# A change to a kernel

A Trainium2 kernel in raw Bass. Each change is traced through the code before it is run; then its result is given, and at the end why.

## The inputs

From the reference program:

~~~python
kernel_name = 'mk_adaln_d1_jaxref_r8_5e3a0b'
~~~

The reference program's inputs, by name, type and shape:

~~~text
L0_attn_x: float32 [4, 1024, 128]
L0_attn_W_q: float32 [128, 128]
L0_attn_W_k: float32 [128, 128]
L0_attn_W_v: float32 [128, 128]
L0_attn_W_o: float32 [128, 128]
L0_ffn_sg: float32 [352, 128]
L0_ffn_su: float32 [352, 128]
L0_ffn_sd: float32 [128, 352]
L0_ffn_rg: float32 [7, 352, 128]
L0_ffn_ru: float32 [7, 352, 128]
L0_ffn_rd: float32 [7, 128, 352]
L0_ffn_wr: float32 [7, 128]
L0_ffn_rb: float32 [7]
L0_c: float32 [4, 128]
L0_wmod: float32 [128, 768]
~~~

## The kernel

This version passes the check below. Parts that the changes do not touch are left out, as marked.

~~~python
from contextlib import ExitStack
import numpy as np
import concourse.bass as bass
from concourse import mybir
F32 = mybir.dt.float32
BF16 = mybir.dt.bfloat16
F32R = mybir.dt.float32r
ALU = mybir.AluOpType
ACT = mybir.ActivationFunctionType
AX = mybir.AxisListType
B, S, D = 4, 1024, 128
NH, DK = 16, 8
HQ = 4
NG = NH // HQ
NQ = B * NG
T = 128
TB = S // T
NT = B * TB
CH = 512
NP = 3
KR = NP * NP * DK
KM = KR + NP
VW = 32
NE, NI = 7, 352
EX = NE + 1
IC = [(0, 128), (128, 128), (256, 96)]
EPS = 1e-5
SCALE = float(DK) ** -0.5
LOW = -3.0e38
CG = CH // T
STEPS = [(c, k, max(0, k - CG * c) * T) for c in range(S // CH) for k in range(CG * (c + 1))]
NS = len(STEPS)
PIECES = []
for _h in range(HQ):
# ... lines 35 to 41 left out
NM = len(PIECES)
EARLY = NM // HQ
SLOTS = 3
STEP_COST, PIECE_COST = 60, 120
SHIFT_SLOT = (NS - 3) * SLOTS
RING = 3
# ... lines 48 to 52 left out
    slots, total = [], 0
    for s, (_, _, q0) in enumerate(STEPS):
# ... lines 55 to 57 left out
    scale = total / sum(PIECE_COST + x[3] for x in PIECES)
    plan, at = [], 0
    for kind, off, p in pieces + late:
        slot = next((s for end, s in slots if at < end), NS * SLOTS - 1)
# ... lines 62 to 71 left out
        out += [x for x in plan if x[0] == s]
    return out
def adaln_block(nc, x_d, wq_d, wk_d, wv_d, wo_d, sw_g_d, sw_u_d, sw_d_d, wr_d, rb_d, c_d, wmod_d,
                cos_d, sin_d, eye_d, tri_d, out_d):
    KPART = [0, 1, 2, 0, 1]
    qs_d = nc.dram_tensor("q_parts_scratch", [NQ, NP, DK * HQ, S], BF16, kind="Internal").ap()
    ks_d = nc.dram_tensor("k_parts_scratch", [NQ, len(KPART), DK * HQ, S], BF16, kind="Internal").ap()
    ctx = ExitStack()
    with ctx:
        def sb(name, shape, dt=F32, at=None):
            return (at or ctx).enter_context(nc.sbuf_tensor(name, shape, dt))
        def sem(name):
            return ctx.enter_context(nc.semaphore(name))
        xs = sb("xs", [T, NT, D])
        eye = sb("eye", [128, 128])
        wo = sb("wo", [D, D])
        gate_a = sb("gate_a", [128, B, D])
        gate_b = sb("gate_b", [128, B, D])
        mod1 = sb("mod1", [D, 2, B])
        mod2 = sb("mod2", [D, 2, B])
        xn = sb("xn", [T, NT, D])
        o_all = xn[:].rearrange("p t d -> p (t d)").rearrange("p (n k e) -> p n k e", n=NQ, k=TB)
# ... lines 94 to 98 left out
        rb = sb("rb", [128, NE])
        wr = sb("wr", [D, NE])
# ... lines 101 to 106 left out
        tri = sb("tri", [T, CH], at=att)
# ... lines 108 to 115 left out
        wq = sb("wq", [D, 2, D], at=pre)
        wk = sb("wk", [D, 2, D], at=pre)
        wv = sb("wv", [D, D], at=pre)
# ... lines 119 to 121 left out
        wmod = sb("wmod", [D, 6, D], at=pre)
        mag = sb("mag", [128, 2, B * D], at=pre)
        cos = sb("cos", [128, S], at=pre)
        sin = sb("sin", [128, S], at=pre)
# ... lines 126 to 130 left out
        moe = ctx
        h2_hi = sb("h2_hi", [D, NT * T], F32R, at=moe)
        h2_lo = sb("h2_lo", [D, NT * T], F32R, at=moe)
        w_raw = sb("w_raw", [D, 2, 2, NI], at=moe)
        w_hi = sb("w_hi", [D, EX, 2, NI], F32R, at=moe)
        w_lo = sb("w_lo", [D, EX, 2, NI], F32R, at=moe)
        wd = sb("wd", [128, EX, len(IC), D], at=moe)
        o_tile = sb("o_tile", [T, NT, D], at=moe)
        oT = sb("oT", [D, 2, CH], at=moe)
        att_o = sb("att_o", [T, 2, CH], at=moe)
        logit = sb("logit", [T, NT, NE], at=moe)
        prob = sb("prob", [T, NT, NE], at=moe)
        rank = sb("rank", [T, NT, NE], at=moe)
        beats = sb("beats", [T, NT, NE], at=moe)
        rsum = sb("rsum", [T, NT], at=moe)
        route = sb("route", [T, NT, NE], at=moe)
        sg = sb("sg", [128, 3, CH], at=moe)
        hid = sb("hid", [128, 2, len(IC), CH], at=moe)
        acc = sb("acc", [T, 2, CG, D], at=moe)
        ps = ctx.enter_context(nc.psum_tensor("ps", [128, 8, CH], F32))
        s_in0 = sem("s_in0")
        s_in = sem("s_in")
        s_x = [sem(f"s_x_row{b}") for b in range(B)]
        s_link = sem("s_link")
# ... lines 155 to 161 left out
        s_seen_act, s_seen_pool, s_seen_dve = sem("s_seen_act"), sem("s_seen_pool"), sem("s_seen_dve")
# ... lines 163 to 200 left out
        s_lg_free = sem("s_lg_free")
# ... lines 202 to 206 left out
        s_wlo = sem("s_wlo")
        s_wd = sem("s_wd")
        s_gu = sem("s_gu")
        s_silu = sem("s_silu")
        s_hid = sem("s_hid")
        s_dn = sem("s_dn")
        s_dn_free = sem("s_dn_free")
        s_res = sem("s_res")
        s_out = sem("s_out")
        block = ctx.enter_context(nc.Block())
        def quad(i, r):
            return 3 * i + r
        def third(i, r):
            return i + r // 3
        FULL = ring_plan(True, True, True)
        FIRST = ring_plan(False, True, True)
        PRE = [("max", 0, p) for p in range(NM)] + [("shift", 0, None)] + [("max", 1, p) for p in range(EARLY)]
# ... lines 224 to 226 left out
        RL = len(FULL)
# ... lines 228 to 249 left out
                    body(i, r)
            for r in (1, 2, 3):
                body(4, r)
        @block.sync
        def _(sp):
            for dst, src in ((c_t[:], c_d), (wmod[:], wmod_d.rearrange("k (j f) -> k j f", j=6)),
                             (eye[:], eye_d)):
                sp.dma_start(dst, src).then_inc(s_in0, 16)
            xv = x_d.rearrange("(t p) d -> p t d", p=T)
            for b in range(B):
                sp.dma_start(xs[:, b * TB:(b + 1) * TB, :], xv[:, b * TB:(b + 1) * TB, :]).then_inc(s_x[b], 16)
            for dst, src in ((wq[:], wq_d.rearrange("j k m -> k j m")), (wk[:], wk_d.rearrange("j k m -> k j m")),
                             (wv[:], wv_d), (cos[:], cos_d), (sin[:], sin_d), (wo[:], wo_d), (tri[:], tri_d),
                             (wr[:], wr_d), (rb[:], rb_d[0:1, :].to_broadcast((128, NE)))):
                sp.dma_start(dst, src).then_inc(s_in, 16)
            with sp.Fori(0, B) as b:
                for u in range(2):
                    for w, (scr, kept) in enumerate(((qs_d, range(NP)), (ks_d, KPART))):
                        sp.wait_ge(s_parts, (b * 2 + u) * 2 + w + 1)
                        for slot, p in enumerate(kept):
                            dst = scr[bass.ds(b * NG, NG), slot, :, u * CH:(u + 1) * CH]
# ... lines 271 to 285 left out
            for u in range(2):
                sp.wait_ge(s_spill[u], B * 16 * (NP + len(KPART)) + 16)
            sp.wait_ge(s_fill, 1)
            for r in range(2):
                load_quad(0, r)
            load_shift(0, 0)
            def body(i, r):
                n = quad(i, r)
                if not (isinstance(i, int) and n + 2 >= NQ):
                    if not (isinstance(i, int) and n == 0):
                        sp.wait_ge(s_scores, n * (2 * NS))
                    load_quad(i, r + 2)
                if not (isinstance(i, int) and n + 1 >= NQ):
                    load_shift(i, r + 1)
            quads(sp, body)
            sp.wait_ge(s_ring_free, ring_base(0, NQ) + 1)
            for c, (i0, w) in enumerate(IC):
                sp.dma_start(wd[0:w, :, c, :], sw_d_d[:, i0:i0 + w, :].rearrange("e p h -> p e h")).then_inc(s_wd, 16)
            for e in range(EX):
                if e >= 2:
                    sp.wait_ge(s_wlo, e - 1)
                sp.dma_start(w_raw[:, e % 2, 0, :], sw_g_d[e, :, :]).then_inc(s_wraw[e % 2], 16)
                sp.dma_start(w_raw[:, e % 2, 1, :], sw_u_d[e, :, :]).then_inc(s_wraw[e % 2], 16)
            ov = out_d.rearrange("(t p) d -> p t d", p=T)
            with sp.Fori(0, B) as b:
                for u in range(2):
                    sp.wait_ge(s_res, b * 2 + u + 1)
                    sp.dma_start(ov[:, bass.ds(b * TB + u * CG, CG), :],
                                 xs[:, bass.ds(b * TB + u * CG, CG), :]).then_inc(s_out, 16)
            sp.wait_ge(s_out, 16 * 2 * B)
        @block.gpsimd
        def _(pool):
            for m in range(3):
                nc.gpsimd.memset(ka[m][64:KM, :], 1.0)
# ... lines 320 to 335 left out
            def body(i, r):
                n = quad(i, r)
                if not (isinstance(i, int) and n + 1 >= NQ):
                    if not (isinstance(i, int) and n == 0):
                        pool.wait_ge(s_pv, n * NS - (NS - 1))
                    values(i, r + 1)
                for s, (c, k, q0) in enumerate(STEPS):
                    if k < CG * c:
                        continue
                    pool.wait_ge(s_exp, n * (2 * NS) + 2 * (s + 1))
                    pool.sem_inc(s_seen_pool, 1)
                    p = probs[s % 4][:, :, 0:T]
                    nc.gpsimd.affine_select(out=p, in_=p, compare_op=ALU.is_ge, fill=0.0, base=0,
                                            pattern=[[0, HQ], [1, T]], channel_multiplier=-1).then_inc(s_mask, 1)
            quads(pool, body)
            for e in range(EX):
                pool.wait_ge(s_whi, e + 1)
                nc.gpsimd.tensor_tensor(w_lo[:, e, :, :], w_raw[:, e % 2, :, :], w_hi[:, e, :, :].bitcast(F32),
                                        ALU.subtract).then_inc(s_wlo, 1)
        @block.scalar
        def _(act):
            act.wait_ge(s_in0, 48)
            nc.scalar.activation(c_s[:], c_t[:], ACT.Silu).then_inc(s_csilu, 1)
            act.wait_ge(s_var, 1)
            nc.scalar.activation(rstd[:], rstd[:], ACT.Sqrt).then_inc(s_std, 1)
            act.wait_ge(s_mod, 1)
# ... lines 362 to 391 left out
            def body(i, r):
                n = quad(i, r)
                first = isinstance(i, int) and n == 0
                for s, (c, k, q0) in enumerate(STEPS):
                    if not (first and s < 4):
                        act.wait_ge(s_pv, n * NS + s - 3)
                    for h in range(2):
                        act.wait_ge(s_scores, n * (2 * NS) + 2 * s + h + 1)
                        nc.scalar.activation(probs[s % 4][:, 2 * h:2 * h + 2, 0:CH - q0], ps[:, 2 * h:2 * h + 2, q0:CH],
                                             ACT.Exp, scale=SCALE).then_inc(s_exp, 1)
                    if s == 1 and not first:
                        copy_out(i, r - 1, 1, None)
                    if s == 5:
                        copy_out(i, r, 0, None)
# ... lines 406 to 428 left out
            for e in range(EX // 2, EX):
                first_part(e)
            act.wait_ge(s_max7, 1)
            nc.scalar.activation(prob[:], logit[:], ACT.Exp).then_inc(s_exp7, 1)
            with act.Fori(0, B) as b:
                for u in range(2):
                    for e in range(EX):
                        for c, (i0, w) in enumerate(IC):
                            g = (b * 2 + u) * (EX * len(IC)) + e * len(IC) + c
                            act.wait_ge(s_gu, g + 1)
                            act.wait_ge(s_hid, g + 1)
                            nc.scalar.activation(sg[0:w, c, :], ps[0:w, 2 * c, :], ACT.Silu).then_inc(s_silu, 1)
        @block.vector
        def _(dve):
            chain = [0]
            def link(ins):
                chain[0] += 1
                ins.then_inc(s_link, 1)
                dve.wait_ge(s_link, chain[0])
            V = nc.vector
# ... lines 449 to 451 left out
            dve.sem_inc(s_gated, 2)
            dve.sem_inc(s_lg_free, 2)
            dve.sem_inc(s_hid, len(IC))
            dve.sem_inc(s_dn_free, 2)
            for u in range(2):
                dve.sem_inc(s_spill[u], 16)
            def tile_stats(t0, count):
                for j in range(count):
                    V.bn_stats(stats[:, bass.ds(t0 + j, 1), :].rearrange("p o s -> p (o s)"),
                               xs[:, bass.ds(t0 + j, 1), :].rearrange("p o s -> p (o s)"))
# ... lines 462 to 498 left out
                link(V.tensor_tensor(mag[:, 1, :], ps[:, bank, :], mag[:, 1, :], ALU.max))
                link(V.scalar_tensor_tensor(g[:].rearrange("p b d -> p (b d)"), mag[:, 0, :], -1.0, mag[:, 1, :],
                                            ALU.add, ALU.mult))
            dve.sem_inc(s_mod, 1)
            dve.wait_ge(s_in, 16 * 9)
            with dve.Fori(0, B) as b:
                for u in range(2):
                    n = b * 2 + u
                    dve.wait_ge(s_spill[u], b * (16 * (NP + len(KPART))) + 16)
                    part = [[qk_parts[:, u, w, p, :] for p in range(NP)] for w in range(2)]
                    ra = [rot[:, u, w, 0, :] for w in range(2)]
# ... lines 510 to 540 left out
            AUX = 7
# ... lines 542 to 612 left out
            def body(i, r):
                n = quad(i, r)
                plan = plan_of(i, r)
                lk = [0]
                first = isinstance(i, int) and n == 0
                lbase = l0 if first else n * AUX + (l0 - 2)
                rbase = ring_base(i, r)
                for k, (s, kind, off, what) in enumerate(plan):
                    if k and kind == "norm" and plan[k - 1][1] == "norm":
                        dve.wait_ge(s_ring_free, rbase + k)
                    dve.wait_ge(s_ring, rbase + (k + 1))
                    ring_item(i, r, k, kind, off, what, (lbase, lk))
                    if kind == "max" and what == NM - 1:
                        dve.wait_ge(s_ring_free, rbase + (k + 1))
                        full_max((r + off) % 3)
# ... lines 628 to 635 left out
            def tile_pair(b, u):
                return b * TB + u * CG
# ... lines 638 to 685 left out
                    V.tensor_tensor(beats[:, :, j + 1:NE], pj.to_broadcast((T, NT, NE - 1 - j)), prob[:, :, j + 1:NE], ALU.is_ge)
                link(V.memset(beats[:, :, j:j + 1], 0.0))
                link(V.tensor_tensor(rank[:], rank[:], beats[:], ALU.add))
            link(V.tensor_scalar(rank[:], rank[:], 1.5, None, ALU.is_lt))
            link(V.tensor_tensor(prob[:], prob[:], rank[:], ALU.mult))
            link(V.reduce_sum(rsum[:], prob[:], AX.X))
            link(V.reciprocal(rsum[:], rsum[:]))
            link(V.tensor_tensor(route[:], prob[:], rsum[:].unsqueeze(2).to_broadcast((T, NT, NE)), ALU.mult))
            base4 = chain[0]
            def gather(b, u, e):
                d = (b * 2 + u) * EX + e
                dve.wait_ge(s_dn, d + 1)
                src = ps[:, 6 + e % 2, :].rearrange("p (j d) -> p j d", j=CG)
                if e == 0:
                    V.tensor_copy(acc[:, u, :, :], src).then_inc(s_dn_free, 1)
                else:
                    dve.wait_ge(s_dn_free, d + 2)
                    for j in range(CG):
                        w = route[:, bass.ds(b * TB + (u * CG + j), 1), e - 1]
                        last = V.scalar_tensor_tensor(acc[:, u, j, :], src[:, j, :], w, acc[:, u, j, :],
                                                      ALU.mult, ALU.add)
                    last.then_inc(s_dn_free, 1)
            def finish(b, u):
                n = b * 2 + u
                dve.wait_ge(s_dn_free, (n + 1) * EX + 2)
                V.tensor_tensor(acc[:, u, :, :], acc[:, u, :, :], gate_b[:, bass.ds(b, 1), :].to_broadcast((T, CG, D)),
                                ALU.mult).then_inc(s_link, 1)
                dve.wait_ge(s_link, n + (base4 + 1))
                xt = xs[:, bass.ds(tile_pair(b, u), CG), :]
                V.tensor_tensor(xt, xt, acc[:, u, :, :], ALU.add).then_inc(s_res, 1)
            with dve.Fori(0, B) as b:
                for u in range(2):
                    for e in range(EX):
                        for c, (i0, w) in enumerate(IC):
                            g = (b * 2 + u) * (EX * len(IC)) + e * len(IC) + c
                            dve.wait_ge(s_silu, g + 1)
                            V.tensor_tensor(hid[0:w, e % 2, c, :], sg[0:w, c, :], ps[0:w, 2 * c + 1, :],
                                            ALU.mult).then_inc(s_hid, 1)
                        if e:
                            gather(b, u, e - 1)
                    gather(b, u, EX - 1)
                    finish(b, u)
        @block.tensor
        def _(pe):
            MM = nc.tensor.matmul
            pe.wait_ge(s_in0, 48)
            pe.wait_ge(s_csilu, 1)
            for k, j in enumerate((0, 1, 3, 4)):
                MM(ps[:, 0, k * B:(k + 1) * B], wmod[:, j, :], c_s[:], start=True, stop=True)
            pe.wait_ge(s_cb, 1)
            for bank, j in ((1, 2), (2, 5)):
                for b in range(B):
                    last = MM(ps[:, bank, b * D:(b + 1) * D], c_b[:, b, :], wmod[:, j, :], start=True, stop=True)
            last.then_inc(s_modps, 1)
            pe.wait_ge(s_mod, 1)
            pe.wait_ge(s_in, 16 * 9)
            for b in range(B):
                for u in range(2):
                    n = b * 2 + u
# ... lines 745 to 863 left out
                    for j in range(CG):
                        last = MM(ps[:, 6 + u, j * NE:(j + 1) * NE], hT[:, u, j * T:(j + 1) * T], wr[:], start=True, stop=True)
                    last.then_inc(s_lg, 1)
            pe.wait_ge(s_lg_free, 2 + 2 * B)
            pe.wait_ge(s_split2, 2 * B)
            pe.wait_ge(s_wlo, EX)
            pe.wait_ge(s_wd, 16 * len(IC))
            def down(b, u, e):
                d = (b * 2 + u) * EX + e
                pe.wait_ge(s_hid, (d + 2) * len(IC))
                pe.wait_ge(s_dn_free, d + 1)
                for j in range(CG):
                    for c, (i0, w) in enumerate(IC):
                        last = MM(ps[:, 6 + e % 2, j * D:(j + 1) * D], hid[0:w, e % 2, c, j * T:(j + 1) * T],
                                  wd[0:w, e, c, :], start=(c == 0), stop=(c == len(IC) - 1))
                last.then_inc(s_dn, 1)
            with pe.Fori(0, B) as b:
                for u in range(2):
                    cols = bass.ds((b * 2 + u) * CH, CH)
                    for e in range(EX):
                        d = (b * 2 + u) * EX + e
                        for c, (i0, w) in enumerate(IC):
                            pe.wait_ge(s_hid, d * len(IC) + c + 1)
                            for g in range(2):
                                trio = ((w_hi, h2_hi), (w_lo, h2_hi), (w_hi, h2_lo))
                                for k, (wt, ht) in enumerate(trio):
                                    last = MM(ps[0:w, 2 * c + g, :], wt[:, e, g, i0:i0 + w], ht[:, cols],
                                              start=(k == 0), stop=(k == 2))
                            last.then_inc(s_gu, 1)
                        if e:
                            down(b, u, e - 1)
                    down(b, u, EX - 1)
_INS = ["x", "wq", "wk", "wv", "wo", "gate", "up", "down", "wr", "rb", "c", "wmod", "cos", "sin", "eye", "tri"]
def kernel(L0_attn_x, L0_attn_W_q, L0_attn_W_k, L0_attn_W_v, L0_attn_W_o, L0_ffn_sg, L0_ffn_su, L0_ffn_sd,
           L0_ffn_rg, L0_ffn_ru, L0_ffn_rd, L0_ffn_wr, L0_ffn_rb, L0_c, L0_wmod):
    import concourse.bacc as bacc
    from concourse.bass_utils import run_bass_kernel_spmd
    def rows(w, swap):
        w = np.asarray(w).reshape(NG, HQ, DK, D)
        if swap:
            w = w[:, :, [d ^ 1 for d in range(DK)], :]
        return w.transpose(0, 2, 1, 3).reshape(D, D).T
    def both(w):
        return np.stack([rows(w, False), rows(w, True)])
# ... lines 908 to 910 left out
    cos = np.cos(ang)[:, dim // 2].T
    sin = np.sin(ang)[:, dim // 2].T * np.where(dim % 2 == 0, -1.0, 1.0)[:, None]
    tri = np.zeros((T, CH), np.float32)
    tri[:, CH - T:] = np.where(np.arange(T)[None, :] > np.arange(T)[:, None], LOW, 0.0)
    def experts(shared, routed):
        return np.concatenate([np.asarray(shared)[None], np.asarray(routed)])
    vals = [
        np.asarray(L0_attn_x).reshape(B * S, D), both(L0_attn_W_q), both(L0_attn_W_k),
        np.asarray(L0_attn_W_v).T, np.asarray(L0_attn_W_o).T,
        experts(L0_ffn_sg, L0_ffn_rg).transpose(0, 2, 1), experts(L0_ffn_su, L0_ffn_ru).transpose(0, 2, 1),
        experts(L0_ffn_sd, L0_ffn_rd).transpose(0, 2, 1), np.asarray(L0_ffn_wr).T,
        np.asarray(L0_ffn_rb).reshape(1, NE), np.asarray(L0_c).T, np.asarray(L0_wmod),
        cos.astype(np.float32), sin.astype(np.float32), np.eye(128, dtype=np.float32), tri,
    ]
    nc = bacc.Bacc("TRN2", target_bir_lowering=False, num_devices=1)
    arrays, args = {}, []
    for name, a in zip(_INS, vals):
        a = np.ascontiguousarray(a)
        arrays[f"in_{name}"] = a
        args.append(nc.dram_tensor(f"in_{name}", a.shape, mybir.dt.from_np(a.dtype), kind="ExternalInput").ap())
    out = nc.dram_tensor("out", (B * S, D), F32, kind="ExternalOutput").ap()
# ... lines 932 to 935 left out
~~~

## The check

Each version is built for the chip and then run in the instruction-level simulator with its race detector on. The run must end, and the outputs must be finite and agree with the reference within bounds. A version can fail by a data race, a semaphore race, a deadlock, NaN or inf, wrong values, a read of memory that it has not written, or a refusal by the build. The simulator fills memory that was never written with NaN and refuses most reads of bytes that still belong to an earlier tile.

## Change 1, to the kernel above

~~~diff
--- before.py
+++ after.py
@@ -4,6 +4,7 @@
 from concourse import mybir
 F32 = mybir.dt.float32
 BF16 = mybir.dt.bfloat16
+I32 = mybir.dt.int32
 F32R = mybir.dt.float32r
 ALU = mybir.AluOpType
 ACT = mybir.ActivationFunctionType
@@ -28,6 +29,15 @@
 SCALE = float(DK) ** -0.5
 LOW = -3.0e38
 CG = CH // T
+TOP = 2
+ST = (TOP * B * S + NE * (T - 1)) // T
+RW = D + 2 * NE
+assert ST % 2 == 0
+CST, _at = {}, 0
+for _name, _w in (("before", T), ("ones", T), ("steps", NT), ("tiles", ST), ("token", NT), ("pad", RW)):
+    CST[_name] = (_at, _w)
+    _at += _w
+CSTW = _at
 STEPS = [(c, k, max(0, k - CG * c) * T) for c in range(S // CH) for k in range(CG * (c + 1))]
 NS = len(STEPS)
 PIECES = []
@@ -72,10 +82,12 @@
         out += [x for x in plan if x[0] == s]
     return out
 def adaln_block(nc, x_d, wq_d, wk_d, wv_d, wo_d, sw_g_d, sw_u_d, sw_d_d, wr_d, rb_d, c_d, wmod_d,
-                cos_d, sin_d, eye_d, tri_d, out_d):
+                cos_d, sin_d, eye_d, tri_d, cst_d, out_d):
     KPART = [0, 1, 2, 0, 1]
     qs_d = nc.dram_tensor("q_parts_scratch", [NQ, NP, DK * HQ, S], BF16, kind="Internal").ap()
     ks_d = nc.dram_tensor("k_parts_scratch", [NQ, len(KPART), DK * HQ, S], BF16, kind="Internal").ap()
+    slot_d = nc.dram_tensor("slot_rows_scratch", [ST * T, RW], F32, kind="Internal").ap()
+    y_d = nc.dram_tensor("routed_results_scratch", [TOP * B * S + T, D], F32, kind="Internal").ap()
     ctx = ExitStack()
     with ctx:
         def sb(name, shape, dt=F32, at=None):
@@ -87,6 +99,8 @@
         wo = sb("wo", [D, D])
         gate_a = sb("gate_a", [128, B, D])
         gate_b = sb("gate_b", [128, B, D])
+        mod2_rows = sb("mod2_rows", [128, 2, B, D])
+        cst = sb("cst", [128, CSTW])
         mod1 = sb("mod1", [D, 2, B])
         mod2 = sb("mod2", [D, 2, B])
         xn = sb("xn", [T, NT, D])
@@ -135,7 +149,8 @@
         w_hi = sb("w_hi", [D, EX, 2, NI], F32R, at=moe)
         w_lo = sb("w_lo", [D, EX, 2, NI], F32R, at=moe)
         wd = sb("wd", [128, EX, len(IC), D], at=moe)
-        o_tile = sb("o_tile", [T, NT, D], at=moe)
+        rows = sb("rows", [T, NT, RW], at=moe)
+        o_tile = rows[:, :, 0:D]
         oT = sb("oT", [D, 2, CH], at=moe)
         att_o = sb("att_o", [T, 2, CH], at=moe)
         logit = sb("logit", [T, NT, NE], at=moe)
@@ -143,10 +158,35 @@
         rank = sb("rank", [T, NT, NE], at=moe)
         beats = sb("beats", [T, NT, NE], at=moe)
         rsum = sb("rsum", [T, NT], at=moe)
-        route = sb("route", [T, NT, NE], at=moe)
-        sg = sb("sg", [128, 3, CH], at=moe)
-        hid = sb("hid", [128, 2, len(IC), CH], at=moe)
+        sel = sb("sel", [T, NT, NE], at=moe)
+        tot = sb("tot", [T, NT, NE], at=moe)
+        scan = sb("scan", [T, 2, NT, NE], at=moe)
+        reached = sb("reached", [T, NE, NT], at=moe)
+        tcount = sb("tcount", [T, NE], at=moe)
+        tend = sb("tend", [T, 2, NE], at=moe)
+        tbase = sb("tbase", [T, NE], at=moe)
+        passed = sb("passed", [1, ST, NE], at=moe)
+        expert_f = sb("expert_f", [1, ST], at=moe)
+        expert = sb("expert", [1, ST], I32, at=moe)
+        slot_f = sb("slot_f", [T, TOP, NT], at=moe)
+        slot = sb("slot", [T, TOP, NT], I32, at=moe)
         acc = sb("acc", [T, 2, CG, D], at=moe)
+        sg = sb("sg", [128, 2, NI], at=moe)
+        srow = sb("srow", [T, 2, RW], at=moe)
+        s_weight = sb("s_weight", [T, ST], at=moe)
+        s_dest_f = sb("s_dest_f", [T, ST], at=moe)
+        s_dest = sb("s_dest", [T, 2], I32, at=moe)
+        shared_only = ExitStack()
+        sgs = sb("sgs", [128, 3, CH], at=shared_only)
+        hid = sb("hid", [128, 2, len(IC), CH], at=shared_only)
+        shared_only.close()
+        h_hi = sb("h_hi", [D, 2, T], F32R, at=moe)
+        h_lo = sb("h_lo", [D, 2, T], F32R, at=moe)
+        hid_s = sb("hid_s", [T, 2, NI], at=moe)
+        hidT = sb("hidT", [128, 2, len(IC), T], at=moe)
+        y_s = sb("y_s", [T, 2, D], at=moe)
+        y_in = [h2_hi[:].bitcast(F32).rearrange("p (t d) -> p t d", t=NT),
+                h2_lo[:].bitcast(F32).rearrange("p (t d) -> p t d", t=NT)]
         ps = ctx.enter_context(nc.psum_tensor("ps", [128, 8, CH], F32))
         s_in0 = sem("s_in0")
         s_in = sem("s_in")
@@ -211,6 +251,27 @@
         s_hid = sem("s_hid")
         s_dn = sem("s_dn")
         s_dn_free = sem("s_dn_free")
+        s_shared = sem("s_shared")
+        s_sel = sem("s_sel")
+        s_prefix = sem("s_prefix")
+        s_slot = sem("s_slot")
+        s_pad_out = sem("s_pad_out")
+        s_scatter = sem("s_scatter")
+        s_srow = [sem(f"s_srow{j}") for j in range(2)]
+        s_rowT = sem("s_rowT")
+        s_meta = sem("s_meta")
+        s_h_hi = sem("s_h_hi")
+        s_h_lo = sem("s_h_lo")
+        s_sgu = sem("s_sgu")
+        s_ssilu = sem("s_ssilu")
+        s_shid = sem("s_shid")
+        s_shidT = sem("s_shidT")
+        s_hidT = sem("s_hidT")
+        s_sdn = sem("s_sdn")
+        s_y = sem("s_y")
+        s_dest_i = sem("s_dest_i")
+        s_y_out = [sem(f"s_y_out{j}") for j in range(2)]
+        s_y_in = [sem(f"s_y_in{b}") for b in range(B)]
         s_res = sem("s_res")
         s_out = sem("s_out")
         block = ctx.enter_context(nc.Block())
@@ -250,6 +311,22 @@
                     body(i, r)
             for r in (1, 2, 3):
                 body(4, r)
+        def slot_steps(eng, first, last, body):
+            for s in range(first, 4):
+                body(0, s)
+            with eng.Fori(2, ST // 2 - 2) as i:
+                for r in range(2):
+                    body(i, r)
+            for s in range(ST - 4, last + 1):
+                body(0, s)
+        def tile(i, r, lag):
+            t = 2 * i + (r - lag)
+            if isinstance(t, int) and not 0 <= t < ST:
+                return None
+            return t, (r - lag) % 2, i + (r - lag) // 2
+        def needs(eng, semaphore, value):
+            if not (isinstance(value, int) and value <= 0):
+                eng.wait_ge(semaphore, value)
         @block.sync
         def _(sp):
             for dst, src in ((c_t[:], c_d), (wmod[:], wmod_d.rearrange("k (j f) -> k j f", j=6)),
@@ -260,7 +337,7 @@
                 sp.dma_start(xs[:, b * TB:(b + 1) * TB, :], xv[:, b * TB:(b + 1) * TB, :]).then_inc(s_x[b], 16)
             for dst, src in ((wq[:], wq_d.rearrange("j k m -> k j m")), (wk[:], wk_d.rearrange("j k m -> k j m")),
                              (wv[:], wv_d), (cos[:], cos_d), (sin[:], sin_d), (wo[:], wo_d), (tri[:], tri_d),
-                             (wr[:], wr_d), (rb[:], rb_d[0:1, :].to_broadcast((128, NE)))):
+                             (wr[:], wr_d), (rb[:], rb_d[0:1, :].to_broadcast((128, NE))), (cst[:], cst_d)):
                 sp.dma_start(dst, src).then_inc(s_in, 16)
             with sp.Fori(0, B) as b:
                 for u in range(2):
@@ -289,6 +366,10 @@
             for r in range(2):
                 load_quad(0, r)
             load_shift(0, 0)
+            pad0, _ = CST["pad"]
+            sp.wait_ge(s_in, 16 * 10)
+            sp.dma_start(slot_d.rearrange("(t p) c -> p t c", p=T),
+                         cst[:, pad0:pad0 + RW].unsqueeze(1).to_broadcast((T, ST, RW))).then_inc(s_pad_out, 16)
             def body(i, r):
                 n = quad(i, r)
                 if not (isinstance(i, int) and n + 2 >= NQ):
@@ -306,12 +387,25 @@
                     sp.wait_ge(s_wlo, e - 1)
                 sp.dma_start(w_raw[:, e % 2, 0, :], sw_g_d[e, :, :]).then_inc(s_wraw[e % 2], 16)
                 sp.dma_start(w_raw[:, e % 2, 1, :], sw_u_d[e, :, :]).then_inc(s_wraw[e % 2], 16)
+            sp.wait_ge(s_scatter, 16 * TOP * NT)
+            def load_rows(i, r):
+                at = tile(i, r, -3)
+                if at:
+                    t, j, times = at
+                    needs(sp, s_rowT, t - 1)
+                    needs(sp, s_meta, t - 1)
+                    sp.dma_start(srow[:, j, :], slot_d[bass.ds(t * T, T), :]).then_inc(s_srow[j], 16)
+            slot_steps(sp, -3, ST - 4, load_rows)
+            yv = y_d[0:TOP * B * S, :].rearrange("(k t p) d -> k p t d", k=TOP, p=T)
+            for j in range(2):
+                sp.wait_ge(s_y_out[j], 16 * (ST // 2))
+            for b in range(B):
+                for k in range(TOP):
+                    sp.dma_start(y_in[k][:, b * TB:(b + 1) * TB, :], yv[k, :, b * TB:(b + 1) * TB, :]).then_inc(s_y_in[b], 16)
             ov = out_d.rearrange("(t p) d -> p t d", p=T)
-            with sp.Fori(0, B) as b:
-                for u in range(2):
-                    sp.wait_ge(s_res, b * 2 + u + 1)
-                    sp.dma_start(ov[:, bass.ds(b * TB + u * CG, CG), :],
-                                 xs[:, bass.ds(b * TB + u * CG, CG), :]).then_inc(s_out, 16)
+            for n in range(2 * B):
+                sp.wait_ge(s_res, n + 1)
+                sp.dma_start(ov[:, n * CG:(n + 1) * CG, :], xs[:, n * CG:(n + 1) * CG, :]).then_inc(s_out, 16)
             sp.wait_ge(s_out, 16 * 2 * B)
         @block.gpsimd
         def _(pool):
@@ -352,6 +446,31 @@
                 pool.wait_ge(s_whi, e + 1)
                 nc.gpsimd.tensor_tensor(w_lo[:, e, :, :], w_raw[:, e % 2, :, :], w_hi[:, e, :, :].bitcast(F32),
                                         ALU.subtract).then_inc(s_wlo, 1)
+            pool.wait_ge(s_pad_out, 16)
+            pool.wait_ge(s_slot, 1)
+            for t in range(NT):
+                for k in range(TOP):
+                    nc.gpsimd.indirect_dma_start(slot_d, bass.IndirectOffsetOnAxis(ap=slot[:, k, t:t + 1], axis=0),
+                                                 rows[:, t, :], None).then_inc(s_scatter, 16)
+            def slot_step(i, r):
+                at = tile(i, r, -1)
+                if at:
+                    t, j, times = at
+                    pool.wait_ge(s_srow[j], 16 * times + 16)
+                    e = pool.value_load(expert[0:1, bass.ds(t, 1)], min_val=0, max_val=NE - 1)
+                    nc.gpsimd.tensor_copy(s_weight[:, bass.ds(t, 1)], srow[:, j, bass.ds(D + e, 1)])
+                    nc.gpsimd.tensor_copy(s_dest_f[:, bass.ds(t, 1)], srow[:, j, bass.ds(D + NE + e, 1)]).then_inc(s_meta, 1)
+                at = tile(i, r, 2)
+                if at:
+                    t, j, times = at
+                    needs(pool, s_y_out[j], 16 * times)
+                    nc.gpsimd.tensor_copy(s_dest[:, j:j + 1], s_dest_f[:, bass.ds(t, 1)]).then_inc(s_dest_i, 1)
+                    pool.wait_ge(s_dest_i, t + 1)
+                    pool.wait_ge(s_y, t + 1)
+                    pool.sem_inc(s_seen_pool, 1)
+                    nc.gpsimd.indirect_dma_start(y_d, bass.IndirectOffsetOnAxis(ap=s_dest[:, j:j + 1], axis=0),
+                                                 y_s[:, j, :], None).then_inc(s_y_out[j], 16)
+            slot_steps(pool, -1, ST + 1, slot_step)
         @block.scalar
         def _(act):
             act.wait_ge(s_in0, 48)
@@ -432,12 +551,41 @@
             nc.scalar.activation(prob[:], logit[:], ACT.Exp).then_inc(s_exp7, 1)
             with act.Fori(0, B) as b:
                 for u in range(2):
-                    for e in range(EX):
-                        for c, (i0, w) in enumerate(IC):
-                            g = (b * 2 + u) * (EX * len(IC)) + e * len(IC) + c
-                            act.wait_ge(s_gu, g + 1)
-                            act.wait_ge(s_hid, g + 1)
-                            nc.scalar.activation(sg[0:w, c, :], ps[0:w, 2 * c, :], ACT.Silu).then_inc(s_silu, 1)
+                    for c, (i0, w) in enumerate(IC):
+                        g = (b * 2 + u) * len(IC) + c
+                        act.wait_ge(s_gu, g + 1)
+                        act.wait_ge(s_hid, g + 1)
+                        nc.scalar.activation(sgs[0:w, c, :], ps[0:w, 2 * c, :], ACT.Silu).then_inc(s_silu, 1)
+            def slot_step(i, r):
+                at = tile(i, r, -1)
+                if at:
+                    t, j, _ = at
+                    act.wait_ge(s_rowT, t + 1)
+                    needs(act, s_sgu, t - 1)
+                    nc.scalar.activation(h_hi[:, j, :], ps[:, 0, 0:T], ACT.Copy).then_inc(s_h_hi, 1)
+                at = tile(i, r, 2)
+                if at:
+                    t, j, times = at
+                    act.wait_ge(s_sdn, t + 1)
+                    act.wait_ge(s_meta, t + 1)
+                    needs(act, s_y_out[j], 16 * times)
+                    act.sem_inc(s_seen_act, 1)
+                    nc.scalar.activation(y_s[:, j, :], ps[:, 6, 0:D], ACT.Copy, scale=s_weight[:, bass.ds(t, 1)]).then_inc(s_y, 1)
+                at = tile(i, r, 0)
+                if at:
+                    t, j, _ = at
+                    act.wait_ge(s_sgu, t + 1)
+                    needs(act, s_shid, t - 1)
+                    nc.scalar.activation(sg[:, j, :], ps[:, 1 + 2 * j, 0:NI], ACT.Silu).then_inc(s_ssilu, 1)
+                at = tile(i, r, 1)
+                if at:
+                    t, j, _ = at
+                    act.wait_ge(s_shidT, t + 1)
+                    needs(act, s_sdn, t - 1)
+                    nc.scalar.activation(hidT[:, j, 0:2, :], ps[:, 5, 0:2 * T].rearrange("p (c t) -> p c t", c=2), ACT.Copy)
+                    w = IC[2][1]
+                    nc.scalar.activation(hidT[0:w, j, 2, :], ps[0:w, 5, 2 * T:3 * T], ACT.Copy).then_inc(s_hidT, 1)
+            slot_steps(act, -1, ST + 1, slot_step)
         @block.vector
         def _(dve):
             chain = [0]
@@ -452,7 +600,7 @@
             dve.sem_inc(s_gated, 2)
             dve.sem_inc(s_lg_free, 2)
             dve.sem_inc(s_hid, len(IC))
-            dve.sem_inc(s_dn_free, 2)
+            dve.sem_inc(s_dn_free, 1)
             for u in range(2):
                 dve.sem_inc(s_spill[u], 16)
             def tile_stats(t0, count):
@@ -499,8 +647,10 @@
                 link(V.tensor_tensor(mag[:, 1, :], ps[:, bank, :], mag[:, 1, :], ALU.max))
                 link(V.scalar_tensor_tensor(g[:].rearrange("p b d -> p (b d)"), mag[:, 0, :], -1.0, mag[:, 1, :],
                                             ALU.add, ALU.mult))
+            link(V.tensor_copy(mod2_rows[:, 0, :, :], ps[:, 3, :].rearrange("p (b d) -> p b d", b=B)))
+            link(V.tensor_scalar(mod2_rows[:, 1, :, :], ps[:, 4, :].rearrange("p (b d) -> p b d", b=B), 1.0, None, ALU.add))
             dve.sem_inc(s_mod, 1)
-            dve.wait_ge(s_in, 16 * 9)
+            dve.wait_ge(s_in, 16 * 10)
             with dve.Fori(0, B) as b:
                 for u in range(2):
                     n = b * 2 + u
@@ -686,45 +836,95 @@
                     V.tensor_tensor(beats[:, :, j + 1:NE], pj.to_broadcast((T, NT, NE - 1 - j)), prob[:, :, j + 1:NE], ALU.is_ge)
                 link(V.memset(beats[:, :, j:j + 1], 0.0))
                 link(V.tensor_tensor(rank[:], rank[:], beats[:], ALU.add))
-            link(V.tensor_scalar(rank[:], rank[:], 1.5, None, ALU.is_lt))
-            link(V.tensor_tensor(prob[:], prob[:], rank[:], ALU.mult))
+            V.tensor_scalar(sel[:], rank[:], TOP - 0.5, None, ALU.is_lt).then_inc(s_sel, 1)
+            dve.wait_ge(s_sel, 1)
+            for b in range(B):
+                V.tensor_tensor(rows[:, b * TB:(b + 1) * TB, 0:D], xn[:, b * TB:(b + 1) * TB, :],
+                                mod2_rows[:, 1, b:b + 1, :].to_broadcast((T, TB, D)), ALU.mult)
+            link(V.tensor_tensor(prob[:], prob[:], sel[:], ALU.mult))
+            for b in range(B):
+                V.tensor_tensor(rows[:, b * TB:(b + 1) * TB, 0:D], rows[:, b * TB:(b + 1) * TB, 0:D],
+                                mod2_rows[:, 0, b:b + 1, :].to_broadcast((T, TB, D)), ALU.add)
             link(V.reduce_sum(rsum[:], prob[:], AX.X))
             link(V.reciprocal(rsum[:], rsum[:]))
-            link(V.tensor_tensor(route[:], prob[:], rsum[:].unsqueeze(2).to_broadcast((T, NT, NE)), ALU.mult))
+            V.tensor_tensor(rows[:, :, D:D + NE], prob[:], rsum[:].unsqueeze(2).to_broadcast((T, NT, NE)), ALU.mult)
+            def table(name, p=128):
+                at, w = CST[name]
+                return cst[0:p, at:at + w]
+            V.scalar_tensor_tensor(rows[:, :, D + NE:RW], rank[:], float(B * S),
+                                   table("token").unsqueeze(2).to_broadcast((T, NT, NE)), ALU.mult, ALU.add)
+            dve.wait_ge(s_prefix, 1)
+            before = ps[:, 2, 0:NT * NE].rearrange("p (t e) -> p t e", t=NT)
+            total = ps[:, 2, NT * NE:2 * NT * NE].rearrange("p (t e) -> p t e", t=NT)
+            V.tensor_copy(tot[:], total)
+            link(V.tensor_copy(scan[:, 0, :, :], total))
+            cur, step = 0, 1
+            while step < NT:
+                V.tensor_copy(scan[:, 1 - cur, 0:step, :], scan[:, cur, 0:step, :])
+                link(V.tensor_tensor(scan[:, 1 - cur, step:NT, :], scan[:, cur, step:NT, :],
+                                     scan[:, cur, 0:NT - step, :], ALU.add))
+                cur, step = 1 - cur, 2 * step
+            incl = scan[:, cur, :, :]
+            link(V.tensor_tensor(reached[:], incl[:, NT - 1, :].unsqueeze(2).to_broadcast((T, NE, NT)),
+                                 table("steps").unsqueeze(1).to_broadcast((T, NE, NT)), ALU.is_gt))
+            link(V.reduce_sum(tcount[:], reached[:], AX.X))
+            link(V.tensor_copy(tend[:, 0, :], tcount[:]))
+            cur_e, step = 0, 1
+            while step < NE:
+                V.tensor_copy(tend[:, 1 - cur_e, 0:step], tend[:, cur_e, 0:step])
+                link(V.tensor_tensor(tend[:, 1 - cur_e, step:NE], tend[:, cur_e, step:NE],
+                                     tend[:, cur_e, 0:NE - step], ALU.add))
+                cur_e, step = 1 - cur_e, 2 * step
+            end = tend[:, cur_e, :]
+            link(V.tensor_tensor(tbase[:], end, tcount[:], ALU.subtract))
+            link(V.tensor_scalar(tbase[:], tbase[:], float(T), None, ALU.mult))
+            link(V.tensor_tensor(tot[:], incl, tot[:], ALU.subtract))
+            link(V.tensor_tensor(tot[:], tot[:], before, ALU.add))
+            link(V.tensor_tensor(tot[:], tot[:], tbase[:].unsqueeze(1).to_broadcast((T, NT, NE)), ALU.add))
+            for k in range(TOP):
+                link(V.tensor_scalar(sel[:], rank[:], float(k), None, ALU.is_equal))
+                link(V.tensor_tensor(beats[:], sel[:], tot[:], ALU.mult))
+                link(V.reduce_sum(slot_f[:, k, :], beats[:], AX.X))
+            V.tensor_copy(slot[:], slot_f[:])
+            link(V.tensor_tensor(passed[:], table("tiles", 1).unsqueeze(2).to_broadcast((1, ST, NE)),
+                                 end[0:1, :].unsqueeze(1).to_broadcast((1, ST, NE)), ALU.is_ge))
+            link(V.reduce_sum(expert_f[:], passed[:], AX.X))
+            V.tensor_scalar(expert[:], expert_f[:], float(NE - 1), None, ALU.min).then_inc(s_slot, 1)
             base4 = chain[0]
-            def gather(b, u, e):
-                d = (b * 2 + u) * EX + e
-                dve.wait_ge(s_dn, d + 1)
-                src = ps[:, 6 + e % 2, :].rearrange("p (j d) -> p j d", j=CG)
-                if e == 0:
-                    V.tensor_copy(acc[:, u, :, :], src).then_inc(s_dn_free, 1)
-                else:
-                    dve.wait_ge(s_dn_free, d + 2)
-                    for j in range(CG):
-                        w = route[:, bass.ds(b * TB + (u * CG + j), 1), e - 1]
-                        last = V.scalar_tensor_tensor(acc[:, u, j, :], src[:, j, :], w, acc[:, u, j, :],
-                                                      ALU.mult, ALU.add)
-                    last.then_inc(s_dn_free, 1)
-            def finish(b, u):
-                n = b * 2 + u
-                dve.wait_ge(s_dn_free, (n + 1) * EX + 2)
-                V.tensor_tensor(acc[:, u, :, :], acc[:, u, :, :], gate_b[:, bass.ds(b, 1), :].to_broadcast((T, CG, D)),
-                                ALU.mult).then_inc(s_link, 1)
-                dve.wait_ge(s_link, n + (base4 + 1))
-                xt = xs[:, bass.ds(tile_pair(b, u), CG), :]
-                V.tensor_tensor(xt, xt, acc[:, u, :, :], ALU.add).then_inc(s_res, 1)
             with dve.Fori(0, B) as b:
                 for u in range(2):
-                    for e in range(EX):
-                        for c, (i0, w) in enumerate(IC):
-                            g = (b * 2 + u) * (EX * len(IC)) + e * len(IC) + c
-                            dve.wait_ge(s_silu, g + 1)
-                            V.tensor_tensor(hid[0:w, e % 2, c, :], sg[0:w, c, :], ps[0:w, 2 * c + 1, :],
-                                            ALU.mult).then_inc(s_hid, 1)
-                        if e:
-                            gather(b, u, e - 1)
-                    gather(b, u, EX - 1)
-                    finish(b, u)
+                    n = b * 2 + u
+                    for c, (i0, w) in enumerate(IC):
+                        dve.wait_ge(s_silu, n * len(IC) + c + 1)
+                        V.tensor_tensor(hid[0:w, u, c, :], sgs[0:w, c, :], ps[0:w, 2 * c + 1, :], ALU.mult).then_inc(s_hid, 1)
+                    dve.wait_ge(s_dn, n + 1)
+                    V.tensor_tensor(acc[:, u, :, :], ps[:, 6, :].rearrange("p (j d) -> p j d", j=CG),
+                                    gate_b[:, bass.ds(b, 1), :].to_broadcast((T, CG, D)), ALU.mult).then_inc(s_dn_free, 1)
+                    dve.wait_ge(s_dn_free, n + 2)
+                    xt = xs[:, bass.ds(tile_pair(b, u), CG), :]
+                    V.tensor_tensor(xt, xt, acc[:, u, :, :], ALU.add).then_inc(s_shared, 1)
+            def slot_step(i, r):
+                at = tile(i, r, -1)
+                if at:
+                    t, j, _ = at
+                    dve.wait_ge(s_h_hi, t + 1)
+                    V.tensor_tensor(h_lo[:, j, :], ps[:, 0, 0:T], h_hi[:, j, :].bitcast(F32), ALU.subtract).then_inc(s_h_lo, 1)
+                at = tile(i, r, 0)
+                if at:
+                    t, j, _ = at
+                    dve.wait_ge(s_ssilu, t + 1)
+                    needs(dve, s_shidT, t - 1)
+                    V.tensor_tensor(hid_s[:, j, :], sg[:, j, :], ps[:, 2 + 2 * j, 0:NI], ALU.mult).then_inc(s_shid, 1)
+            slot_steps(dve, -1, ST + 1, slot_step)
+            dve.wait_ge(s_shared, 2 * B)
+            for n in range(2 * B):
+                b, ts = n // 2, slice(n * CG, (n + 1) * CG)
+                if n % 2 == 0:
+                    dve.wait_ge(s_y_in[b], 16 * TOP)
+                link(V.tensor_tensor(acc[:, n % 2, :, :], y_in[0][:, ts, :], y_in[1][:, ts, :], ALU.add))
+                link(V.tensor_tensor(acc[:, n % 2, :, :], acc[:, n % 2, :, :], gate_b[:, b:b + 1, :].to_broadcast((T, CG, D)),
+                                     ALU.mult))
+                V.tensor_tensor(xs[:, ts, :], xs[:, ts, :], acc[:, n % 2, :, :], ALU.add).then_inc(s_res, 1)
         @block.tensor
         def _(pe):
             MM = nc.tensor.matmul
@@ -733,12 +933,12 @@
             for k, j in enumerate((0, 1, 3, 4)):
                 MM(ps[:, 0, k * B:(k + 1) * B], wmod[:, j, :], c_s[:], start=True, stop=True)
             pe.wait_ge(s_cb, 1)
-            for bank, j in ((1, 2), (2, 5)):
+            for bank, j in ((1, 2), (2, 5), (3, 3), (4, 4)):
                 for b in range(B):
                     last = MM(ps[:, bank, b * D:(b + 1) * D], c_b[:, b, :], wmod[:, j, :], start=True, stop=True)
             last.then_inc(s_modps, 1)
             pe.wait_ge(s_mod, 1)
-            pe.wait_ge(s_in, 16 * 9)
+            pe.wait_ge(s_in, 16 * 10)
             for b in range(B):
                 for u in range(2):
                     n = b * 2 + u
@@ -864,36 +1064,81 @@
                     for j in range(CG):
                         last = MM(ps[:, 6 + u, j * NE:(j + 1) * NE], hT[:, u, j * T:(j + 1) * T], wr[:], start=True, stop=True)
                     last.then_inc(s_lg, 1)
-            pe.wait_ge(s_lg_free, 2 + 2 * B)
+            pe.wait_ge(s_sel, 1)
+            for name, at in (("before", 0), ("ones", 1)):
+                c0, w = CST[name]
+                last = MM(ps[:, 2, at * NT * NE:(at + 1) * NT * NE], cst[:, c0:c0 + w],
+                          sel[:].rearrange("p t e -> p (t e)"), start=True, stop=True)
+            last.then_inc(s_prefix, 1)
+            pe.wait_ge(s_slot, 1)
             pe.wait_ge(s_split2, 2 * B)
-            pe.wait_ge(s_wlo, EX)
+            pe.wait_ge(s_wlo, 1)
             pe.wait_ge(s_wd, 16 * len(IC))
-            def down(b, u, e):
-                d = (b * 2 + u) * EX + e
-                pe.wait_ge(s_hid, (d + 2) * len(IC))
-                pe.wait_ge(s_dn_free, d + 1)
+            def gate_up(b, u):
+                n = b * 2 + u
+                cols = bass.ds(n * CH, CH)
+                for c, (i0, w) in enumerate(IC):
+                    pe.wait_ge(s_hid, n * len(IC) + c + 1)
+                    for g in range(2):
+                        trio = ((w_hi, h2_hi), (w_lo, h2_hi), (w_hi, h2_lo))
+                        for k, (wt, ht) in enumerate(trio):
+                            last = MM(ps[0:w, 2 * c + g, :], wt[:, 0, g, i0:i0 + w], ht[:, cols],
+                                      start=(k == 0), stop=(k == 2))
+                    last.then_inc(s_gu, 1)
+            def down(n, u):
+                pe.wait_ge(s_hid, (n + 2) * len(IC))
+                pe.wait_ge(s_dn_free, n + 1)
                 for j in range(CG):
                     for c, (i0, w) in enumerate(IC):
-                        last = MM(ps[:, 6 + e % 2, j * D:(j + 1) * D], hid[0:w, e % 2, c, j * T:(j + 1) * T],
-                                  wd[0:w, e, c, :], start=(c == 0), stop=(c == len(IC) - 1))
+                        last = MM(ps[:, 6, j * D:(j + 1) * D], hid[0:w, u, c, j * T:(j + 1) * T],
+                                  wd[0:w, 0, c, :], start=(c == 0), stop=(c == len(IC) - 1))
                 last.then_inc(s_dn, 1)
             with pe.Fori(0, B) as b:
                 for u in range(2):
-                    cols = bass.ds((b * 2 + u) * CH, CH)
-                    for e in range(EX):
-                        d = (b * 2 + u) * EX + e
-                        for c, (i0, w) in enumerate(IC):
-                            pe.wait_ge(s_hid, d * len(IC) + c + 1)
-                            for g in range(2):
-                                trio = ((w_hi, h2_hi), (w_lo, h2_hi), (w_hi, h2_lo))
-                                for k, (wt, ht) in enumerate(trio):
-                                    last = MM(ps[0:w, 2 * c + g, :], wt[:, e, g, i0:i0 + w], ht[:, cols],
-                                              start=(k == 0), stop=(k == 2))
-                            last.then_inc(s_gu, 1)
-                        if e:
-                            down(b, u, e - 1)
-                    down(b, u, EX - 1)
-_INS = ["x", "wq", "wk", "wv", "wo", "gate", "up", "down", "wr", "rb", "c", "wmod", "cos", "sin", "eye", "tri"]
+                    gate_up(b, u)
+                    down(b * 2 + u, u)
+            pe.wait_ge(s_shared, 2 * B)
+            pe.wait_ge(s_wlo, EX)
+            def expert_of(t):
+                return pe.value_load(expert[0:1, bass.ds(t, 1)], min_val=0, max_val=NE - 1)
+            def slot_step(i, r):
+                at = tile(i, r, -1)
+                if at:
+                    t, j, times = at
+                    pe.wait_ge(s_srow[j], 16 * times + 16)
+                    needs(pe, s_h_lo, t)
+                    nc.tensor.transpose(ps[:, 0, 0:T], srow[:, j, 0:D], eye[:]).then_inc(s_rowT, 1)
+                at = tile(i, r, 0)
+                if at:
+                    t, j, _ = at
+                    e = expert_of(t)
+                    pe.wait_ge(s_h_lo, t + 1)
+                    needs(pe, s_shid, t - 1)
+                    for k, (ht, wt) in enumerate(((h_hi, w_hi), (h_hi, w_lo), (h_lo, w_hi))):
+                        for g in range(2):
+                            last = MM(ps[:, 1 + 2 * j + g, 0:NI], ht[:, j, :], wt[:, bass.ds(e + 1, 1), g, :],
+                                      start=(k == 0), stop=(k == 2))
+                    last.then_inc(s_sgu, 1)
+                at = tile(i, r, 2)
+                if at:
+                    t, j, _ = at
+                    e = expert_of(t)
+                    pe.wait_ge(s_hidT, t + 1)
+                    needs(pe, s_y, t)
+                    for c, (i0, w) in enumerate(IC):
+                        last = MM(ps[:, 6, 0:D], hidT[0:w, j, c, :], wd[0:w, bass.ds(e + 1, 1), c, :],
+                                  start=(c == 0), stop=(c == len(IC) - 1))
+                    last.then_inc(s_sdn, 1)
+                at = tile(i, r, 1)
+                if at:
+                    t, j, _ = at
+                    pe.wait_ge(s_shid, t + 1)
+                    needs(pe, s_hidT, t)
+                    for c, (i0, w) in enumerate(IC):
+                        last = nc.tensor.transpose(ps[0:w, 5, c * T:(c + 1) * T], hid_s[:, j, i0:i0 + w], eye[:])
+                    last.then_inc(s_shidT, 1)
+            slot_steps(pe, -1, ST + 1, slot_step)
+_INS = ["x", "wq", "wk", "wv", "wo", "gate", "up", "down", "wr", "rb", "c", "wmod", "cos", "sin", "eye", "tri", "cst"]
 def kernel(L0_attn_x, L0_attn_W_q, L0_attn_W_k, L0_attn_W_v, L0_attn_W_o, L0_ffn_sg, L0_ffn_su, L0_ffn_sd,
            L0_ffn_rg, L0_ffn_ru, L0_ffn_rd, L0_ffn_wr, L0_ffn_rb, L0_c, L0_wmod):
     import concourse.bacc as bacc
@@ -912,6 +1157,11 @@
     sin = np.sin(ang)[:, dim // 2].T * np.where(dim % 2 == 0, -1.0, 1.0)[:, None]
     tri = np.zeros((T, CH), np.float32)
     tri[:, CH - T:] = np.where(np.arange(T)[None, :] > np.arange(T)[:, None], LOW, 0.0)
+    cst = {"before": np.arange(T)[:, None] < np.arange(T)[None, :], "ones": np.ones((T, T)),
+           "steps": np.tile(T * np.arange(NT), (T, 1)), "tiles": np.tile(np.arange(ST), (T, 1)),
+           "token": np.arange(T)[:, None] + T * np.arange(NT)[None, :],
+           "pad": np.concatenate([np.zeros((T, D + NE)), TOP * B * S + np.tile(np.arange(T)[:, None], (1, NE))], axis=1)}
+    cst = np.concatenate([cst[name] for name in CST], axis=1).astype(np.float32)
     def experts(shared, routed):
         return np.concatenate([np.asarray(shared)[None], np.asarray(routed)])
     vals = [
@@ -920,7 +1170,7 @@
         experts(L0_ffn_sg, L0_ffn_rg).transpose(0, 2, 1), experts(L0_ffn_su, L0_ffn_ru).transpose(0, 2, 1),
         experts(L0_ffn_sd, L0_ffn_rd).transpose(0, 2, 1), np.asarray(L0_ffn_wr).T,
         np.asarray(L0_ffn_rb).reshape(1, NE), np.asarray(L0_c).T, np.asarray(L0_wmod),
-        cos.astype(np.float32), sin.astype(np.float32), np.eye(128, dtype=np.float32), tri,
+        cos.astype(np.float32), sin.astype(np.float32), np.eye(128, dtype=np.float32), tri, cst,
     ]
     nc = bacc.Bacc("TRN2", target_bir_lowering=False, num_devices=1)
     arrays, args = {}, []
~~~

### Trace

1. Diff inventory.
   - Constants: TOP=2, ST=(8192+889)//128=70, RW=142, and the CST table, 532 columns wide.
   - DRAM: slot_d [8960,142] and y_d [8320,128].
   - SBUF: mod2_rows, cst, rows (o_tile becomes a view of it), sel, tot, scan, reached, tcount, tend, tbase, passed, expert, slot, srow, s_weight, s_dest. sgs/hid share space with h_hi, h_lo, hid_s, hidT, y_s. y_in lies over h2_hi/h2_lo.
   - 27 new semaphores.
   - SP: cst load, pad DMA, row loads, y_in loads, unrolled output.
   - Pool: 64 scatters into slot_d, a per-tile expert lookup, 70 scatters into y_d.
   - ACT, DVE, PE: a shared-expert loop and a slot pipeline on banks 0 to 6. DVE also builds the routing table. PE adds banks 3 and 4 to the modulation and uses bank 2 for the prefix sums.

2. Space. The printed lasting tensors after the change come to roughly 204.7 KB (decimal), including the 18432-byte sgs/hid peak, against about 212,800 bytes usable. Lines 94-98 and 101-106 are left out, so the total cannot be formed. The later h_hi..y_s group is 8960 bytes and fits inside that peak.

3. Modulation. `(3, 3), (4, 4)` write banks 3 and 4 before `last.then_inc(s_modps, 1)`, and DVE copies both before `sem_inc(s_mod, 1)`. mod2_rows is therefore written long before rows reads it. The s_in waits of DVE and PE become 160 for ten loads. Whether a left-out line still waits for 144 is not visible.

4. Routing arithmetic. The constant before[p,m]=p<m gives exclusive counts inside a token tile, and ones gives totals; 2*224=448 columns fit bank 2. The scan runs steps 1,2,4,8,16 and ends in half 1. tend runs steps 1,2,4 and also ends in half 1. reached compares the count with 128*n, n=0..31, which is ceil(count/128), at most 32. slot = tbase*128 + exclusive tile sum + before. The largest tile count is floor(9081/128)=70, so slots stay under 8960.

5. Is sel overwritten while PE reads it? DVE rewrites it in the k loop after `dve.wait_ge(s_prefix, 1)`, which follows PE's reads. Bank 2 is reused by gate_up only after `pe.wait_ge(s_slot, 1)`, after DVE's last read of `before`. Whether a left-out reader of bank 2 precedes the prefix matmul is not shown.

6. rows: the product, then a link on prob, then the addition; in-order DVE completion is covered by the link. Weights and destinations precede the many links before s_slot. Destination = rank*4096+token, exact in fp32. Rank 0 and 1 give rows 0..8191, each once.

7. Shared expert. s_hid starts at 3; down(0) waits for 6 and for s_dn_free 1, which is the seed. DVE waits s_dn n+1, writes acc, then waits s_dn_free n+2. At n=7 these are 27, 8, 8, 9, and s_shared ends at 8. DVE rewrites hid[u] only after the down of n-2, since it waited on s_dn. PE reads only expert 0 here, and `s_wlo` 1 covers both of its halves.

8. Loop forms. slot_steps covers s=4..65 in the Fori (i=2..32), and the tail starts at 66. load_rows has t=s+3, from 0 at s=-3 to 69 at s=66. For s=4 with lag 2, t=2, j=0, times=1, agreeing with t//2.

9. Deadlock check at step s. PE transposes s+1 (needs h_lo of s), does gate/up of s (h_lo of s), down of s-2 (hidT of s-2), transposes of s-1 (shid of s-1). All of these come from step s-1. ACT copies s+1, writes y of s-2, does silu of s and hidT of s-1; each PE partner lies in the same step and none needs later ACT work. At s=-1 PE runs only tile 0's row transpose. At s=71 only tile 69's down and output run. No cycle.

10. Buffers. h_hi[j] is rewritten after s_sgu t-1, hid_s[j] after s_shidT t-1, hidT[j] after s_sdn t-1, sg[j] after s_shid t-1, y_s[j] after s_y_out[j] 16*(t//2). Bank 0 is held by s_h_lo, banks 1+2j and 2+2j by s_shid, bank 5 by s_hidT, bank 6 by s_y. srow[j] is reloaded after both s_rowT and s_meta, so s_srow[j] never has two loads in flight.

11. Does Pool read s_dest_f before its own write lands? At step s it has either waited for the s_srow of tile s+1, issued after s_meta s, or in the tail passed an s_dest_i wait on a later Pool copy. Each core reads its own partitions. Closed.

12. slot_d: the pad write completes under `pool.wait_ge(s_pad_out, 16)` before any scatter, and SP reads after s_scatter 1024. The 64 scatters overlap in time but name distinct rows.

13. y_d: do two scatters in flight name one row? Pad rows carry `TOP * B * S + np.tile(np.arange(T)...)`, so slot p of any padded tile goes to row 8192+p. Pool's only wait on an earlier scatter is `needs(pool, s_y_out[j], 16 * times)`. For t=69 this is s_y_out[1]>=544, tiles 1,3,..,67. Tile 68 increments s_y_out[0], which nothing waits on until SP's final 560.

14. Are tiles 68 and 69 both padded? Used tiles are the sum of ceil(count/128), between 64 and 70 and usually about 67 or 68. Both are then wholly pad, and both scatters write rows 8192..8319. Pool's waits between them are s_y_out[1] 544, s_dest_i 70 and s_y 70. s_y for tile 69 follows s_y_out[1], and s_y_out[0] only up to tile 66, so no path leads from completion of tile 68's scatter to issue of tile 69's. Partial last tiles next to other pads can do the same.

15. Does the queue order them? The Trainium skill's page on DMA bandwidth and descriptors says two DMAs on one engine or queue are not ordered in their writes, and only the completion semaphore orders them. Both write zeros (zero row, zero weight) and SP never reads rows from 8192 up, so values are unharmed; the overlap itself remains.

16. Finish. SP waits 560 on both s_y_out before reading y_d. h2 is dead by then through s_shared. Each s_y_in[b] wait is the full 32. DVE's final links are unrolled and count on correctly.

17. Weighing. Arithmetic, pipeline and buffer reuse close. Space and the left-out s_in waits stay open without evidence against them. The one printed hole is the write-write overlap of consecutive y_d scatters on the pad rows, whose harmless values could let it through if the detector does not follow indirect rows. The forecast is a data race, held with moderate confidence.

Verdict before the run: it fails with a data race (chance of passing: 45 in 100).

### Result

The version failed with a data race.

~~~text
RaceCondition: Single-core race (core 0)
WRITE(routed_results_scratch) without proper synchronization with prior op WRITE(routed_results_scratch) that updates s_y_out0 to 544, but this WRITE only waited on s_y_out0 >= 528. Both are SDMA packets (numbered per (queue, engine) ring, over the whole run, in the order their producers registered them): prior is packet #130 on SWDGE queue 0 (qPoolDynamic) engine 8; current is packet #131 on SWDGE queue 0 (qPoolDynamic) engine 8: same ring (engine 8), but no packet from #130 up to (not including) #131 carries DMB or WB, and a bit on the later packet itself orders nothing before it. Remedy: DM [cut]
Prior Instruction I-1294 :  PL DMACopy out=[dt.float32@routed_results_scratch_set:[[128, 8320], [1, 128]]] in=[dt.float32@y_s_set:[[256, 128], [1, 128]], dt.int32@s_dest_set:[[2, 128], [1, 1]], R[Pool_last_index_1292]] queue=qPoolDynamic mode=Copy oob_is_err=True cce_op=AluOpType.bypass single_packet=False ant_dge_precooked=False  update:S[s_y_out0]+=16
Current Instruction I-1302 :  PL DMACopy out=[dt.float32@routed_results_scratch_set:[[128, 8320], [1, 128]]] in=[dt.float32@y_s_set+128:[[256, 128], [1, 128]], dt.int32@s_dest_set+1:[[2, 128], [1, 1]], R[Pool_last_index_1300]] queue=qPoolDynamic mode=Copy oob_is_err=True cce_op=AluOpType.bypass single_packet=False ant_dge_precooked=False  update:S[s_y_out1]+=16
~~~

## Trying a fix

Steps 13 and 14 found this missing wait. In the message 544 is the thirty-fourth even tile, tile 66; tile 67's scatter on s_y_out1 has behind it only the 528 that tile 66 awaited. Waiting for the preceding scatter's full count also covers tiles 68 and 69.

~~~diff
--- before.py
+++ after.py
@@ -468,4 +468,5 @@
                     pool.wait_ge(s_dest_i, t + 1)
                     pool.wait_ge(s_y, t + 1)
+                    needs(pool, s_y_out[1 - j], 16 * (times + j))
                     pool.sem_inc(s_seen_pool, 1)
                     nc.gpsimd.indirect_dma_start(y_d, bass.IndirectOffsetOnAxis(ap=s_dest[:, j:j + 1], axis=0),
~~~

The wait covers all earlier tiles of the other parity: for tile 67 it is s_y_out[0]>=544, for tile 68 s_y_out[1]>=544, for tile 69 s_y_out[0]>=560. Tile 0 needs none. Each counted scatter was issued earlier on Pool, so no cycle arises, and no space or count changes. The remaining risk is a fault in the final y_in reads or outputs, which the stopped run may not have reached; their printed waits close. Chance of passing: 88 in 100.

The patched version passed the check.

The pass confirms the cause: with tile 66's scatter awaited, the reported pair is ordered, and no later fault appeared. The patched version was not run on a chip. The wait cures the fault but orders more than needed: every `y_d` scatter now waits for its predecessor, also where the rows are distinct, so two of them no longer overlap. The double buffers stay, and the printed code shows no second place to mend.

## Why change 1 failed

The Trainium skill's page on DMA bandwidth and descriptors gives the rule: DMAs on one queue are not ordered in their writes, and only a completion semaphore orders them. Before the change there was no `y_d`: DVE added the expert results into `acc` from PSUM, ordered by `s_dn_free`.

A chip would lose nothing (not run): pad slots write zeros, and `yv` reads only `y_d[0:TOP * B * S, :]`.

The trace in hindsight. The verdict before the run was right, and steps 13 and 14 decided it. Step 14 worked it out on tiles 68 and 69, and its remark on "Partial last tiles" allows for the pair that was reported. Step 1 is false: "27 new semaphores" should be 26 (6 + 2 + 12 + 2 + 4). The used-tile count in step 14, "usually about 67 or 68", was an estimate. The space doubt of step 2 is settled, since the program was built and ran. The doubt in step 17 whether the detector follows indirect rows is likely settled too: earlier neighbours were equally unordered but were not reported. Steps 2, 3 and 5 left points to unprinted lines; the patched version passed with those lines as they are.

To carry over. When an indirect scatter is double-buffered with one completion semaphore per parity, check whether two neighbouring scatters can name the same destination row, padding or dump rows included, because the same queue does not order their writes.
